# A change to a kernel

A Trainium2 kernel in Tile for eight cores. Each change is traced through the code before it is run; then its result is given, and at the end why.

## The inputs

From the reference program:

~~~python
kernel_name = 'mk_rec_standalone_d1_rec_r8_3a41ec'
~~~

The reference program's inputs, by name, type and shape, before any split over the cores:

~~~text
r_x: bfloat16 [512, 32, 128]
r_noise: bfloat16 [512, 32, 8]
L0_rec_ln1_w: bfloat16 [128]
L0_rec_ln1_b: bfloat16 [128]
L0_rec_ln2_w: bfloat16 [128]
L0_rec_ln2_b: bfloat16 [128]
L0_rec_Wq: bfloat16 [4, 128, 32]
L0_rec_Wk: bfloat16 [4, 128, 32]
L0_rec_Wv: bfloat16 [4, 128, 32]
L0_rec_Wo: bfloat16 [128, 128]
L0_rec_bo: bfloat16 [128]
L0_rec_Wr: bfloat16 [128, 8]
L0_rec_br: bfloat16 [8]
L0_rec_Wn: bfloat16 [128, 8]
L0_rec_bn: bfloat16 [8]
L0_rec_Wsk: bfloat16 [128, 1]
L0_rec_bsk: bfloat16 [1]
L0_rec_W1: bfloat16 [8, 128, 512]
L0_rec_b1: bfloat16 [8, 512]
L0_rec_W2: bfloat16 [8, 512, 128]
L0_rec_b2: bfloat16 [8, 128]
~~~

## The kernel

This version passes the check below.

~~~python
from concourse import mybir, bass
from concourse.kernels.custom_comms.mesh import tile_mesh_allgather_device
dt = mybir.dt
A = mybir.AluOpType
F = mybir.ActivationFunctionType
AX = mybir.AxisListType
BF, FP = dt.bfloat16, dt.float32
SH = ("core_a", "core_b", "hbm")
NW = 4
EPS = 1e-5
CAP = 192
NS = 8 * CAP
HC = NS // 2
H16, I32, U16 = dt.float16, dt.int32, dt.uint16
SCALE = 128.0 ** -0.5
def input_shard_spec():
    return {"r_x": (SH, None, None), "r_noise": (SH, None, None)}
def kernel(tc, ins, outs):
    nc = tc.nc
    L = lambda n: ins["L0_rec_" + n][:]
    with tc.tile_pool(name="const", bufs=1) as cp, \
         tc.tile_pool(name="work", bufs=2) as wp, \
         tc.tile_pool(name="psA", bufs=1, space=bass.MemoryType.PSUM) as psA, \
         tc.tile_pool(name="psB", bufs=4, space=bass.MemoryType.PSUM) as psB:
        nc.scalar.preload_act_table_set("natural_log_exp_and_others")
        x = cp.tile([128, NW, 4, 128], BF, name="x")
        xs = ins["r_x"].rearrange("b t c -> (b t) c").rearrange("(w p i) c -> p w i c", w=NW, p=128)
        for w in range(NW):
            nc.sync.dma_start(out=x[:, w], in_=xs[:, w])
        Wq = cp.tile([128, 4, 32], BF, name="Wq")
        Wk = cp.tile([128, 4, 32], BF, name="Wk")
        Wv = cp.tile([128, 4, 32], BF, name="Wv")
        for t, n in ((Wq, "Wq"), (Wk, "Wk"), (Wv, "Wv")):
            nc.scalar.dma_start(out=t[:], in_=L(n).rearrange("h c s -> c h s"))
        vec = cp.tile([128, 4], BF, name="vec")
        for j, n in enumerate(("ln1_w", "ln1_b", "ln2_w", "ln2_b")):
            nc.scalar.dma_start(out=vec[:, j:j + 1], in_=L(n).rearrange("(c o) -> c o", o=1))
        Wo = cp.tile([128, 128], BF, name="Wo")
        nc.scalar.dma_start(out=Wo[:], in_=L("Wo"))
        Wr = cp.tile([128, 17], BF, name="Wr")
        nc.scalar.dma_start(out=Wr[:, 0:8], in_=L("Wr"))
        nc.scalar.dma_start(out=Wr[:, 8:16], in_=L("Wn"))
        nc.scalar.dma_start(out=Wr[:, 16:17], in_=L("Wsk"))
        rows = cp.tile([1, 128 + 17], BF, name="rows")
        row = lambda n: L(n).rearrange("(o c) -> o c", o=1)
        nc.scalar.dma_start(out=rows[:, 0:128], in_=row("bo"))
        nc.scalar.dma_start(out=rows[:, 128:136], in_=row("br"))
        nc.scalar.dma_start(out=rows[:, 136:144], in_=row("bn"))
        nc.scalar.dma_start(out=rows[:, 144:145], in_=row("bsk"))
        noi = cp.tile([128, NW, 4, 8], BF, name="noi")
        nc.sync.dma_start(out=noi[:], in_=ins["r_noise"].rearrange("b t e -> (b t) e").rearrange("(w p i) e -> p w i e", w=NW, p=128))
        W1 = cp.tile([128, 8, 512], BF, name="W1")
        W2 = cp.tile([128, 8, 4, 128], BF, name="W2")
        nc.sync.dma_start(out=W1[:], in_=L("W1").rearrange("e c f -> c e f"))
        nc.sync.dma_start(out=W2[:], in_=L("W2").rearrange("e (k p) c -> p e k c", p=128))
        b1 = cp.tile([128, 8, 4], BF, name="b1")
        b2r = cp.tile([1, 8 * 128], BF, name="b2r")
        nc.sync.dma_start(out=b1[:], in_=L("b1").rearrange("e (k p) -> p e k", p=128), allow_slow_non_contiguous=True)
        nc.sync.dma_start(out=b2r[:], in_=L("b2").rearrange("(o e) c -> o (e c)", o=1))
        b2 = cp.tile([128, 8], BF, name="b2")
        nc.sync.dma_start(out=b2[:], in_=L("b2").rearrange("e c -> c e"), allow_slow_non_contiguous=True)
        b2f = cp.tile([128, 8], FP, name="b2f")
        nc.vector.tensor_copy(b2f[:], b2[:])
        vecf = cp.tile([128, 4], FP, name="vecf")
        nc.vector.tensor_copy(vecf[:], vec[:])
        b1f = cp.tile([128, 8, 4], FP, name="b1f")
        nc.vector.tensor_copy(b1f[:], b1[:])
        epst = cp.tile([128, 1], FP, name="epst")
        nc.gpsimd.memset(epst[:], EPS)
        ones = cp.tile([128, 128], BF, name="ones")
        nc.gpsimd.memset(ones[:], 1.0)
        ident = cp.tile([128, 128], BF, name="ident")
        nc.gpsimd.affine_select(out=ident[:], in_=ones[:], pattern=[[-1, 128]], compare_op=A.is_equal, fill=0.0, base=0, channel_multiplier=1)
        zer = cp.tile([128, 128], BF, name="zer")
        nc.gpsimd.memset(zer[:], 0.0)
        mask = cp.tile([128, 4, 32], BF, name="mask")
        for b in range(4):
            nc.gpsimd.affine_select(out=mask[b * 32:(b + 1) * 32], in_=zer[b * 32:(b + 1) * 32].rearrange("p (j k) -> p j k", j=4),
                                    pattern=[[0, 4], [-1, 32]], compare_op=A.is_ge, fill=-1e30, base=0, channel_multiplier=1)
        on16 = cp.tile([128, 128], H16, name="on16")
        nc.gpsimd.memset(on16[:], 1.0)
        id16 = ident
        tri = cp.tile([128, 128], BF, name="tri")
        nc.gpsimd.affine_select(out=tri[:], in_=ones[:], pattern=[[1, 128]], compare_op=A.is_gt, fill=0.0, base=0, channel_multiplier=-1)
        ioq = cp.tile([128, NS // 16], H16, name="ioq")
        nc.gpsimd.iota(ioq[:], [[1, NS // 16]], base=1, channel_multiplier=0, allow_small_or_imprecise_dtypes=True)
        ior = cp.tile([128, 16], H16, name="ior")
        nc.gpsimd.iota(ior[:], [[1, 16]], base=0, channel_multiplier=0, allow_small_or_imprecise_dtypes=True)
        tokc = cp.tile([128, 2, 4], H16, name="tokc")
        nc.gpsimd.iota(tokc[:], [[0, 2], [128, 4]], base=0, channel_multiplier=1, allow_small_or_imprecise_dtypes=True)
        ebase = cp.tile([128, 8], FP, name="ebase")
        nc.gpsimd.iota(ebase[:], [[CAP, 8]], base=16, channel_multiplier=0, allow_small_or_imprecise_dtypes=True)
        pidx = cp.tile([128, 1], I32, name="pidx")
        nc.gpsimd.iota(pidx[:], [[0, 1]], base=0, channel_multiplier=1)
        pr_i = cp.tile([128, 2], I32, name="pr_i")
        nc.vector.tensor_scalar(out=pr_i[:, 0:1], in0=pidx[:], scalar1=15, scalar2=None, op0=A.bitwise_and)
        nc.vector.tensor_scalar(out=pr_i[:, 1:2], in0=pidx[:], scalar1=4, scalar2=None, op0=A.logical_shift_right)
        pr_f = cp.tile([128, 2], FP, name="pr_f")
        nc.vector.tensor_copy(pr_f[:], pr_i[:])
        rep16 = cp.tile([128, 8, 16], H16, name="rep16")
        nc.vector.tensor_scalar(out=rep16[:], in0=ior[:].unsqueeze(1).broadcast_to([128, 8, 16]), scalar1=pr_f[:, 0:1], scalar2=None, op0=A.is_equal)
        bmask = cp.tile([128, 8], H16, name="bmask")
        nc.vector.tensor_scalar(out=bmask[:], in0=ior[:, 0:8], scalar1=pr_f[:, 1:2], scalar2=None, op0=A.is_equal)
        Mall = cp.tile([128, NW, 5, 8], BF, name="Mall")
        nc.gpsimd.memset(Mall[:], 0.0)
        Rall = cp.tile([128, NW, 5, 8], FP, name="Rall")
        x1all = cp.tile([128, NW, 4, 128], FP, name="x1all")
        nxall = cp.tile([128, NW, 512], BF, name="nxall")
        gall = cp.tile([128, NW, 2, 4], FP, name="gall")
        gov = cp.tile([128, NW, 2, 4], FP, name="gov")
        eall = cp.tile([128, NW, 2, 4, 8], FP, name="eall")
        mine = cp.tile([128, NW * 512], BF, name="mine")
        def layernorm(src, dst):
            st = wp.tile([128, 4, 6], FP, name="st")
            mv = wp.tile([128, 4, 2], FP, name="mv")
            for i in range(4):
                nc.vector.bn_stats(out=st[:, i], in_=src[:, i])
            for i in range(4):
                nc.vector.bn_aggr(out=mv[:, i], in_=st[:, i])
            rs = wp.tile([128, 4], FP, name="rs")
            nc.scalar.activation(rs[:], mv[:, :, 1], F.Ln, bias=epst[:])
            nc.scalar.activation(rs[:], rs[:], F.Exp, scale=-0.5)
            for i in range(4):
                nc.vector.tensor_scalar(out=dst[:, i], in0=src[:, i], scalar1=mv[:, i, 0:1], scalar2=rs[:, i:i + 1], op0=A.subtract, op1=A.mult)
        def transp(src, out, wcol, bcol, perm):
            p = psB.tile([128, 1024], BF, name="mmp")
            for i in range(4):
                nc.tensor.transpose(out=p[:, i * 128:(i + 1) * 128], in_=src[:, i], identity=ident[:])
            o = out.rearrange("c (q i) -> c i q", i=4) if perm else out.rearrange("c (i q) -> c i q", i=4)
            nc.scalar.activation(o, p[:, 0:512].rearrange("c (i q) -> c i q", i=4), F.Identity, bias=vecf[:, bcol:bcol + 1], scale=vecf[:, wcol:wcol + 1])
        def pre(w):
            ln = wp.tile([128, 4, 128], BF, name="ln")
            layernorm(x[:, w], ln)
            hT = wp.tile([128, 512], BF, name="hT")
            transp(ln, hT[:], 0, 1, True)
            qk = []
            for t, n in ((Wq, "qT"), (Wk, "kT")):
                p = psB.tile([128, 512], FP, name="mmp")
                nc.tensor.matmul(p[:], lhsT=t[:].rearrange("c h s -> c (h s)"), rhs=hT[:], start=True, stop=True)
                s = wp.tile([128, 512], BF, name=n)
                nc.scalar.activation(s[:], p[:], F.Copy)
                qk.append(s)
            qT, kT = qk
            pv = psB.tile([128, 512], FP, name="mmp")[:].rearrange("p (i c) -> p i c", i=4)
            for j in range(4):
                nc.tensor.matmul(pv[:, j], lhsT=hT[:, j * 128:(j + 1) * 128], rhs=Wv[:].rearrange("c h s -> c (h s)"), start=True, stop=True)
            v = wp.tile([128, 4, 128], BF, name="v")
            nc.scalar.activation(v[:], pv, F.Copy)
            sc = psA.tile([128, 4, 512], FP, name="att")
            for h in range(4):
                nc.tensor.matmul(sc[:, h, 0:128], lhsT=ident[:], rhs=mask[:].rearrange("p j k -> p (j k)"), start=True, stop=False, skip_group_check=True)
            for j in range(4):
                for b in range(4):
                    for h in range(4):
                        c = j * 128 + b * 32
                        nc.tensor.matmul(sc[b * 32:(b + 1) * 32, h, j * 32:(j + 1) * 32], lhsT=qT[h * 32:(h + 1) * 32, c:c + 32],
                                         rhs=kT[h * 32:(h + 1) * 32, c:c + 32], start=False, stop=True, skip_group_check=True, tile_position=(h * 32, b * 32))
            scv = sc[:, :, 0:128].rearrange("p h (j k) -> p h j k", j=4)
            mx = wp.tile([128, 4, 4], FP, name="mx")
            nc.vector.tensor_reduce(out=mx[:], in_=scv, axis=AX.X, op=A.max)
            dlt = wp.tile([128, 4, 4, 32], FP, name="dlt")
            nc.vector.tensor_tensor(out=dlt[:], in0=scv, in1=mx[:].unsqueeze(3).broadcast_to([128, 4, 4, 32]), op=A.subtract)
            pe = wp.tile([128, 4, 4, 32], BF, name="pe")
            nc.scalar.activation(pe[:], dlt[:], F.Exp, scale=SCALE)
            sm = wp.tile([128, 4, 4], FP, name="sm")
            nc.vector.tensor_reduce(out=sm[:], in_=pe[:], axis=AX.X, op=A.add)
            rc = wp.tile([128, 4, 4], BF, name="rc")
            with nc.allow_low_precision("softmax normaliser"):
                nc.vector.reciprocal(rc[:], sm[:])
            pn = wp.tile([128, 4, 4, 32], BF, name="pn")
            nc.gpsimd.tensor_tensor(out=pn[:], in0=pe[:], in1=rc[:].unsqueeze(3).broadcast_to([128, 4, 4, 32]), op=A.mult)
            pT = wp.tile([128, 4, 4, 32], BF, name="pT")
            nc.vector.transpose(out=pT[:].rearrange("p h j q -> p (h j q)"), in_=pn[:].rearrange("p h j q -> p (h j q)"))
            av = psA.tile([128, 4, 512], FP, name="att")
            for j in range(4):
                for h in range(4):
                    for b in range(4):
                        nc.tensor.matmul(av[h * 32:(h + 1) * 32, b, j * 32:(j + 1) * 32], lhsT=v[b * 32:(b + 1) * 32, j, h * 32:(h + 1) * 32],
                                         rhs=pT[b * 32:(b + 1) * 32, h, j], start=True, stop=True, skip_group_check=True, tile_position=(b * 32, h * 32))
            aT = wp.tile([128, 512], BF, name="aT")
            nc.scalar.activation(aT[:].rearrange("c (j b q) -> c b j q", j=4, b=4), av[:, :, 0:128].rearrange("c b (j q) -> c b j q", j=4), F.Copy)
            px = psB.tile([128, 512], FP, name="mmp")[:].rearrange("p (i c) -> p i c", i=4)
            nc.tensor.matmul(px, lhsT=ident[:], rhs=x[:, w], start=True, stop=False, skip_group_check=True)
            for i in range(4):
                nc.tensor.matmul(px[:, i], lhsT=ones[0:1, :], rhs=rows[:, 0:128], start=False, stop=False, skip_group_check=True)
                nc.tensor.matmul(px[:, i], lhsT=aT[:].rearrange("c (q i) -> c i q", i=4)[:, i], rhs=Wo[:], start=False, stop=True, skip_group_check=True)
            x1 = x1all[:, w]
            nc.scalar.activation(x1, px, F.Copy)
            ln2 = wp.tile([128, 4, 128], BF, name="ln")
            layernorm(x1, ln2)
            nxT = nxall[:, w]
            transp(ln2, nxT, 2, 3, False)
            pr = psB.tile([128, 512], FP, name="mmp")[:].rearrange("p (i c) -> p i c", i=4)
            for i in range(4):
                nc.tensor.matmul(pr[:, i, 0:17], lhsT=ones[0:1, :], rhs=rows[:, 128:145], start=True, stop=False, skip_group_check=True)
                nc.tensor.matmul(pr[:, i, 0:17], lhsT=nxT[:, i * 128:(i + 1) * 128], rhs=Wr[:], start=False, stop=True, skip_group_check=True)
            rt = wp.tile([128, 4, 17], FP, name="rt")
            nc.vector.tensor_copy(rt[:], pr[:, :, 0:17])
            t1 = wp.tile([128, 4, 8], FP, name="t1")
            nc.scalar.activation(t1[:], rt[:, :, 8:16], F.Abs)
            nc.scalar.activation(t1[:], t1[:], F.Exp, scale=-1.0)
            nc.scalar.activation(t1[:], t1[:], F.Ln, bias=1.0)
            ny = wp.tile([128, 4, 8], FP, name="ny")
            nc.vector.scalar_tensor_tensor(out=ny[:], in0=rt[:, :, 8:16], scalar=0.0, in1=t1[:], op0=A.max, op1=A.add)
            nc.vector.tensor_tensor(out=ny[:], in0=ny[:], in1=noi[:, w], op=A.mult)
            nc.vector.tensor_tensor(out=ny[:], in0=ny[:], in1=rt[:, :, 0:8], op=A.add)
            m1 = wp.tile([128, 4], FP, name="m1")
            m2 = wp.tile([128, 4], FP, name="m2")
            bc = lambda t: t[:].unsqueeze(2).broadcast_to([128, 4, 8])
            nc.vector.tensor_reduce(out=m1[:], in_=ny[:], axis=AX.X, op=A.max)
            E = eall[:, w]
            nc.vector.tensor_tensor(out=E[:, 0], in0=ny[:], in1=bc(m1), op=A.is_ge)
            nk = wp.tile([128, 4, 8], FP, name="nk")
            nc.vector.scalar_tensor_tensor(out=nk[:], in0=E[:, 0], scalar=-1e30, in1=ny[:], op0=A.mult, op1=A.add)
            nc.vector.tensor_reduce(out=m2[:], in_=nk[:], axis=AX.X, op=A.max)
            nc.vector.tensor_tensor(out=E[:, 1], in0=nk[:], in1=bc(m2), op=A.is_ge)
            ns = wp.tile([128, 4], FP, name="ns")
            nc.vector.tensor_scalar(out=ns[:], in0=rt[:, :, 16], scalar1=0.0, scalar2=None, op0=A.is_le)
            g = wp.tile([128, 2, 4], FP, name="g")
            d = wp.tile([128, 4], FP, name="d")
            nc.vector.tensor_tensor(out=d[:], in0=m2[:], in1=m1[:], op=A.subtract)
            nc.scalar.activation(d[:], d[:], F.Exp)
            s1 = wp.tile([128, 4], FP, name="s1")
            nc.vector.tensor_scalar(out=s1[:], in0=d[:], scalar1=1.0, scalar2=None, op0=A.add)
            nc.vector.reciprocal(s1[:], s1[:])
            nc.vector.tensor_tensor(out=g[:, 0], in0=ns[:], in1=s1[:], op=A.mult)
            nc.vector.tensor_tensor(out=g[:, 1], in0=g[:, 0], in1=d[:], op=A.mult)
            En = wp.tile([128, 2, 4, 8], FP, name="En")
            nc.vector.tensor_tensor(out=En[:], in0=E, in1=ns[:].unsqueeze(1).unsqueeze(3).broadcast_to([128, 2, 4, 8]), op=A.mult)
            nc.vector.tensor_tensor(out=Mall[:, w, 0:4], in0=En[:, 0], in1=En[:, 1], op=A.add)
            pk = psB.tile([128, 512], FP, name="mmp")
            pkv = pk[:, 0:40].rearrange("p (i e) -> p i e", i=5)
            nc.tensor.matmul(pkv, lhsT=tri[:], rhs=Mall[:, w], start=True, stop=False, skip_group_check=True)
            for i in range(4):
                nc.tensor.matmul(pkv[:, i + 1:5], lhsT=ones[:], rhs=Mall[:, w, i:i + 1].broadcast_to([128, 4 - i, 8]), start=False, stop=(i == 3), skip_group_check=True)
            R = Rall[:, w]
            nc.vector.tensor_copy(R, pkv)
            T = wp.tile([128, 4, 8], FP, name="T")
            nc.vector.tensor_tensor(out=T[:], in0=R[:, 0:4], in1=ebase[:].unsqueeze(1).broadcast_to([128, 4, 8]), op=A.add)
            nc.vector.scalar_tensor_tensor(out=T[:], in0=R[:, 0:4], scalar=float(CAP), in1=T[:], op0=A.is_lt, op1=A.mult)
            nc.vector.tensor_tensor(out=En[:], in0=En[:], in1=T[:].unsqueeze(1).broadcast_to([128, 2, 4, 8]), op=A.mult)
            sl = wp.tile([128, 2, 4], FP, name="sl")
            nc.vector.tensor_reduce(out=sl[:], in_=En[:], axis=AX.X, op=A.add)
            nc.vector.scalar_tensor_tensor(out=gall[:, w], in0=sl[:], scalar=0.0, in1=g[:], op0=A.is_gt, op1=A.mult)
            nc.vector.tensor_tensor(out=gov[:, w], in0=g[:], in1=gall[:, w], op=A.subtract)
            si = wp.tile([128, 2, 4], I32, name="si")
            nc.vector.tensor_copy(si[:], sl[:])
            qi = wp.tile([128, 2, 4], I32, name="qi")
            nc.vector.tensor_scalar(out=qi[:], in0=si[:], scalar1=4, scalar2=None, op0=A.logical_shift_right)
            nc.vector.tensor_scalar(out=si[:], in0=si[:], scalar1=15, scalar2=None, op0=A.bitwise_and)
            qf = wp.tile([128, 2, 4], H16, name="qf")
            rf = wp.tile([128, 2, 4], H16, name="rf")
            nc.vector.tensor_copy(qf[:], qi[:])
            nc.vector.tensor_copy(rf[:], si[:])
            Oq = wp.tile([128, 2, 4, NS // 16], H16, name="Oq")
            shp = [128, 2, 4, NS // 16]
            nc.vector.tensor_tensor(out=Oq[:], in0=ioq[:].unsqueeze(1).unsqueeze(1).broadcast_to(shp), in1=qf[:].unsqueeze(3).broadcast_to(shp), op=A.is_equal)
            Or = wp.tile([128, 2, 4, 16], H16, name="Or")
            shp = [128, 2, 4, 16]
            nc.vector.tensor_tensor(out=Or[:], in0=ior[:].unsqueeze(1).unsqueeze(1).broadcast_to(shp), in1=rf[:].unsqueeze(3).broadcast_to(shp), op=A.is_equal)
            Ow = wp.tile([128, 8, 8, 16], H16, name="Ow")
            shp = [128, 8, 8, 16]
            nc.vector.tensor_tensor(out=Ow[:], in0=Or[:].rearrange("p k i r -> p (k i) r").unsqueeze(2).broadcast_to(shp),
                                    in1=tokc[:].rearrange("p k i -> p (k i)").unsqueeze(2).unsqueeze(3).broadcast_to(shp), op=A.mult)
            slg = wp.tile([128, 2, 4], H16, name="slg")
            nc.vector.tensor_scalar(out=slg[:], in0=sl[:], scalar1=-16.0, scalar2=0.0, op0=A.add, op1=A.max)
            sb = wp.tile([128, 2, 4, 8], H16, name="sb")
            nc.vector.tensor_tensor(out=sb[:], in0=slg[:].unsqueeze(3).broadcast_to([128, 2, 4, 8]), in1=bmask[:].unsqueeze(1).unsqueeze(1).broadcast_to([128, 2, 4, 8]), op=A.mult)
            pi = psB.tile([128, 512], FP, name="mmp")
            rpl = rep16[:].rearrange("p a b -> p (a b)")
            nc.tensor.matmul(pi[:, 96:160], lhsT=rpl, rhs=sb[:].rearrange("p k i g -> p (k i g)"), start=True, stop=True, skip_group_check=True)
            for k in range(2):
                for i in range(4):
                    nc.tensor.matmul(pi[:, 0:NS // 16], lhsT=Ow[:, k * 4 + i].rearrange("p a b -> p (a b)"), rhs=Oq[:, k, i], start=(k + i == 0), stop=(k + i == 4), skip_group_check=True)
            ix = wp.tile([128, 176], U16, name="ix", bufs=4)
            nc.vector.memset(ix[:, 160:176], 0)
            nc.vector.tensor_copy(ix[:, 0:160], pi[:, 0:160])
            return ix
        def ffn(w, ix):
            xg = wp.tile([128, 2, HC], BF, name="xg")
            for k in range(2):
                nc.gpsimd.indirect_copy(xg[:, k].unsqueeze(2), nxall[:, w].unsqueeze(2), ix[:, k * HC // 16:(k + 1) * HC // 16], i_know_this_is_slow=True)
            y = wp.tile([128, NS], BF, name="y", bufs=4)
            for e in range(8):
                hh = wp.tile([128, 4, CAP], BF, name="hh")
                for k in range(4):
                    if k % 2 == 0:
                        p = psB.tile([128, 512], FP, name="mmp")
                    ps = p[:, k % 2 * 256:k % 2 * 256 + CAP]
                    nc.tensor.matmul(ps, lhsT=W1[:, e, k * 128:(k + 1) * 128], rhs=xg[:, e // 4, e % 4 * CAP:(e % 4 + 1) * CAP], start=True, stop=True, skip_group_check=True)
                    if k % 2:
                        nc.vector.tensor_scalar(out=hh[:, k], in0=ps, scalar1=b1f[:, e, k:k + 1], scalar2=0.0, op0=A.add, op1=A.max)
                    else:
                        nc.scalar.activation(hh[:, k], ps, F.Relu, bias=b1f[:, e, k:k + 1])
                py = psB.tile([128, 512], FP, name="mmp")
                for k in range(4):
                    nc.tensor.matmul(py[:, 0:CAP], lhsT=W2[:, e, k], rhs=hh[:, k], start=(k == 0), stop=(k == 3), skip_group_check=True)
                nc.scalar.activation(y[:, e * CAP:(e + 1) * CAP], py[:, 0:CAP], F.Identity, bias=b2f[:, e:e + 1])
            return y
        def combine(w, ix, y):
            yg = wp.tile([128, 2, 516], BF, name="yg")
            ov = mine[:].rearrange("p (w i c) -> p w i c", w=NW, i=4)
            for k in range(2):
                nc.gpsimd.indirect_copy(yg[:, k].unsqueeze(2), y[:].unsqueeze(2), ix[:, 96 + k * 32:96 + k * 32 + 33], i_know_this_is_slow=True)
                p = psB.tile([128, 1024], BF, name="mmp")
                for i in range(4):
                    nc.tensor.transpose(out=p[:, i * 128:(i + 1) * 128], in_=yg[:, k, i * 128:(i + 1) * 128], identity=ident[:])
                for i in range(4):
                    nc.vector.scalar_tensor_tensor(out=(x1all[:, w, i] if k == 0 else ov[:, w, i]), in0=p[:, i * 128:(i + 1) * 128], scalar=gall[:, w, k, i:i + 1], in1=x1all[:, w, i], op0=A.mult, op1=A.add)
        def dense(w):
            G = wp.tile([128, 4, 8], FP, name="G")
            t2 = wp.tile([128, 4, 8], FP, name="t2")
            nc.vector.tensor_tensor(out=G[:], in0=eall[:, w, 0], in1=gov[:, w, 0].unsqueeze(2).broadcast_to([128, 4, 8]), op=A.mult)
            nc.vector.tensor_tensor(out=t2[:], in0=eall[:, w, 1], in1=gov[:, w, 1].unsqueeze(2).broadcast_to([128, 4, 8]), op=A.mult)
            nc.vector.tensor_tensor(out=G[:], in0=G[:], in1=t2[:], op=A.add)
            for e in range(8):
                hh = wp.tile([128, 4, 512], BF, name="hh")
                for k in range(4):
                    p = psB.tile([128, 512], FP, name="mmp")
                    nc.tensor.matmul(p[:], lhsT=W1[:, e, k * 128:(k + 1) * 128], rhs=nxall[:, w], start=True, stop=True)
                    if k % 2:
                        nc.vector.tensor_scalar(out=hh[:, k], in0=p[:], scalar1=b1f[:, e, k:k + 1], scalar2=0.0, op0=A.add, op1=A.max)
                    else:
                        nc.scalar.activation(hh[:, k], p[:], F.Relu, bias=b1f[:, e, k:k + 1])
                py = psB.tile([128, 512], FP, name="mmp")[:].rearrange("p (i c) -> p i c", i=4)
                for i in range(4):
                    nc.tensor.matmul(py[:, i], lhsT=ones[0:1, :], rhs=b2r[:, e * 128:(e + 1) * 128], start=True, stop=False, skip_group_check=True)
                    for k in range(4):
                        nc.tensor.matmul(py[:, i], lhsT=hh[:, k, i * 128:(i + 1) * 128], rhs=W2[:, e, k], start=False, stop=(k == 3), skip_group_check=True)
                for i in range(4):
                    nc.vector.scalar_tensor_tensor(out=x1all[:, w, i], in0=py[:, i], scalar=G[:, i, e:e + 1], in1=x1all[:, w, i], op0=A.mult, op1=A.add)
        ix = {}
        y = {}
        ix[0] = pre(0)
        ix[1] = pre(1)
        y[0] = ffn(0, ix[0])
        ix[2] = pre(2)
        y[1] = ffn(1, ix[1])
        ix[3] = pre(3)
        flg = cp.tile([128, 1], FP, name="flg")
        flgi = cp.tile([128, 1], I32, name="flgi")
        nc.vector.tensor_reduce(out=flg[:], in_=Rall[:, :, 4], axis=AX.XY, op=A.max)
        nc.vector.tensor_copy(flgi[:], flg[:])
        rv = nc.values_load(flgi[0:1, 0:1])
        with tc.If(rv > CAP):
            for w in range(NW):
                dense(w)
        combine(0, ix[0], y[0])
        y[2] = ffn(2, ix[2])
        combine(1, ix[1], y[1])
        y[3] = ffn(3, ix[3])
        combine(2, ix[2], y[2])
        combine(3, ix[3], y[3])
        ev = cp.tile([128, 8, NW * 512], BF, name="ev")
        tile_mesh_allgather_device(tc, ev[:], mine[:], "R p f -> S p R f", replica_groups=[list(range(8))])
        of = outs[0].rearrange("b t c -> (b t) c").rearrange("(r w p i) c -> p r w (i c)", r=8, w=NW, p=128)
        for r in range(8):
            nc.sync.dma_start(out=of[:, r], in_=ev[:, r].rearrange("p (w f) -> p w f", w=NW))
~~~

## The check

Each version is built for the chip and then run in the instruction-level simulator with its race detector on. The run must end, and the outputs must be finite and agree with the reference within bounds. A version can fail by a data race, a semaphore race, a deadlock, NaN or inf, wrong values, a read of memory that it has not written, or a refusal by the build. The simulator fills memory that was never written with NaN and refuses most reads of bytes that still belong to an earlier tile. Tile gives a tile its slot at its first write; tiles of one tag take their slots in the order in which the code first writes them, while other ready work may be reordered; a deadlock over slots is found when the kernel is built.

## Change 1, to the kernel above

~~~diff
--- before.py
+++ after.py
@@ -8,8 +8,9 @@
 SH = ("core_a", "core_b", "hbm")
 NW = 4
 EPS = 1e-5
-CAP = 192
+CAP = 96
 NS = 8 * CAP
+NQ = NS // 16
 HC = NS // 2
 H16, I32, U16 = dt.float16, dt.int32, dt.uint16
 SCALE = 128.0 ** -0.5
@@ -268,13 +269,13 @@
             nc.vector.tensor_tensor(out=sb[:], in0=slg[:].unsqueeze(3).broadcast_to([128, 2, 4, 8]), in1=bmask[:].unsqueeze(1).unsqueeze(1).broadcast_to([128, 2, 4, 8]), op=A.mult)
             pi = psB.tile([128, 512], FP, name="mmp")
             rpl = rep16[:].rearrange("p a b -> p (a b)")
-            nc.tensor.matmul(pi[:, 96:160], lhsT=rpl, rhs=sb[:].rearrange("p k i g -> p (k i g)"), start=True, stop=True, skip_group_check=True)
+            nc.tensor.matmul(pi[:, NQ:NQ + 64], lhsT=rpl, rhs=sb[:].rearrange("p k i g -> p (k i g)"), start=True, stop=True, skip_group_check=True)
             for k in range(2):
                 for i in range(4):
                     nc.tensor.matmul(pi[:, 0:NS // 16], lhsT=Ow[:, k * 4 + i].rearrange("p a b -> p (a b)"), rhs=Oq[:, k, i], start=(k + i == 0), stop=(k + i == 4), skip_group_check=True)
             ix = wp.tile([128, 176], U16, name="ix", bufs=4)
-            nc.vector.memset(ix[:, 160:176], 0)
-            nc.vector.tensor_copy(ix[:, 0:160], pi[:, 0:160])
+            nc.vector.memset(ix[:, NQ + 64:NQ + 80], 0)
+            nc.vector.tensor_copy(ix[:, 0:NQ + 64], pi[:, 0:NQ + 64])
             return ix
         def ffn(w, ix):
             xg = wp.tile([128, 2, HC], BF, name="xg")
@@ -301,28 +302,28 @@
             yg = wp.tile([128, 2, 516], BF, name="yg")
             ov = mine[:].rearrange("p (w i c) -> p w i c", w=NW, i=4)
             for k in range(2):
-                nc.gpsimd.indirect_copy(yg[:, k].unsqueeze(2), y[:].unsqueeze(2), ix[:, 96 + k * 32:96 + k * 32 + 33], i_know_this_is_slow=True)
+                nc.gpsimd.indirect_copy(yg[:, k].unsqueeze(2), y[:].unsqueeze(2), ix[:, NQ + k * 32:NQ + k * 32 + 33], i_know_this_is_slow=True)
                 p = psB.tile([128, 1024], BF, name="mmp")
                 for i in range(4):
                     nc.tensor.transpose(out=p[:, i * 128:(i + 1) * 128], in_=yg[:, k, i * 128:(i + 1) * 128], identity=ident[:])
                 for i in range(4):
                     nc.vector.scalar_tensor_tensor(out=(x1all[:, w, i] if k == 0 else ov[:, w, i]), in0=p[:, i * 128:(i + 1) * 128], scalar=gall[:, w, k, i:i + 1], in1=x1all[:, w, i], op0=A.mult, op1=A.add)
-        def dense(w):
-            G = wp.tile([128, 4, 8], FP, name="G")
-            t2 = wp.tile([128, 4, 8], FP, name="t2")
+        def dense(w, fb):
+            G = fb[5]
+            t2 = fb[6]
             nc.vector.tensor_tensor(out=G[:], in0=eall[:, w, 0], in1=gov[:, w, 0].unsqueeze(2).broadcast_to([128, 4, 8]), op=A.mult)
             nc.vector.tensor_tensor(out=t2[:], in0=eall[:, w, 1], in1=gov[:, w, 1].unsqueeze(2).broadcast_to([128, 4, 8]), op=A.mult)
             nc.vector.tensor_tensor(out=G[:], in0=G[:], in1=t2[:], op=A.add)
             for e in range(8):
-                hh = wp.tile([128, 4, 512], BF, name="hh")
+                hh = fb[4]
                 for k in range(4):
-                    p = psB.tile([128, 512], FP, name="mmp")
+                    p = fb[k % 2]
                     nc.tensor.matmul(p[:], lhsT=W1[:, e, k * 128:(k + 1) * 128], rhs=nxall[:, w], start=True, stop=True)
                     if k % 2:
                         nc.vector.tensor_scalar(out=hh[:, k], in0=p[:], scalar1=b1f[:, e, k:k + 1], scalar2=0.0, op0=A.add, op1=A.max)
                     else:
                         nc.scalar.activation(hh[:, k], p[:], F.Relu, bias=b1f[:, e, k:k + 1])
-                py = psB.tile([128, 512], FP, name="mmp")[:].rearrange("p (i c) -> p i c", i=4)
+                py = fb[2 + e % 2][:].rearrange("p (i c) -> p i c", i=4)
                 for i in range(4):
                     nc.tensor.matmul(py[:, i], lhsT=ones[0:1, :], rhs=b2r[:, e * 128:(e + 1) * 128], start=True, stop=False, skip_group_check=True)
                     for k in range(4):
@@ -342,9 +343,11 @@
         nc.vector.tensor_reduce(out=flg[:], in_=Rall[:, :, 4], axis=AX.XY, op=A.max)
         nc.vector.tensor_copy(flgi[:], flg[:])
         rv = nc.values_load(flgi[0:1, 0:1])
+        fb = [psB.tile([128, 512], FP, name="mmp") for _ in range(4)]
+        fb += [cp.tile([128, 4, 512], BF, name="fbh"), cp.tile([128, 4, 8], FP, name="fbG"), cp.tile([128, 4, 8], FP, name="fbt")]
         with tc.If(rv > CAP):
             for w in range(NW):
-                dense(w)
+                dense(w, fb)
         combine(0, ix[0], y[0])
         y[2] = ffn(2, ix[2])
         combine(1, ix[1], y[1])
~~~

### Trace

1. Hunks in order.
 - Constants: `CAP = 96`, so NS = 768, HC = 384, and the new `NQ = NS // 16` = 48. This resizes `ioq`, `ebase`, `Oq`, `xg`, `hh` and `y`.
 - Index build: `pi` columns move from 96:160 to 48:112, and the `ix` memset moves to 112:128.
 - `combine`: the index slice becomes `NQ + k * 32`.
 - `dense(w, fb)`: G, t2, hh, p and py come from a list instead of the pools.
 - Call site: four `mmp` tiles in psB and three tiles in `cp` are created before `tc.If`.

2. Who writes `pi` and `ix`? The first matmul writes `pi[:, 48:112]` (64 columns, matching `sb` 2·4·8). The eight following write `pi[:, 0:48]`, with rhs `Oq[:, k, i]` of 48 columns. `start=(k + i == 0)` holds only on the first of the eight. Per the Trainium skill's PSUM page, that start clears bits for the whole bank but no data. Columns 48:112 belong to a finished group, so nothing is lost. The copy reads 0:112, all written. `ix` is 176 wide: 0:112 copied, 112:128 zeroed, 128:176 never written.

3. Does any read reach 128:176? In ffn, k=0 reads 0:24 and k=1 reads 24:48. That is 24·16 = 384 indices, equal to HC. In combine, k=0 reads 48:81. Columns 48:80 hold the 512 slots for k=0, and column 80 belongs to k=1, a valid index. k=1 reads 80:113, where column 112 is the zero from the memset. The output has 516 elements and 33·16 = 528 indices. No unwritten column is read. The start 24·2 = 48 bytes is aligned to the 2-byte element.

4. Do the slot numbers still agree? `ebase` is 16 + 96e. Expert 0 position 0 gives 16: q = 1, r = 0, matching `ioq` entry 0 (base 1). A middle case, e=3, R=50, gives 16+288+50 = 354: q = 22, r = 2, column 21, 21·16+2 = 338 = 3·96+50. The last, e=7, R=95, gives 783: q = 48, r = 15, column 47, index 767. `slg` subtracts 16 and also gives 767, inside `y` of 768. fp16 holds all of these exactly, and 511 for tokens too. Rounding in the H16 tiles is not an issue.

5. ffn shapes. `ps = p[:, k % 2 * 256:k % 2 * 256 + CAP]` gives 0:96 and 256:352 in one bank. `xg[:, e // 4, e % 4 * CAP:...]` for e=7 is xg[:, 1, 288:384], the end of HC. `py[:, 0:96]` and `y[:, 672:768]` fit. Every element of `xg`, `hh` and `y` is written before it is read.

6. What happens when a count exceeds 96? With 512 tokens per window and two choices over eight experts, the mean before skipping is 128, so the fallback may well run, depending on how many tokens `ns` removes. A token with R ≥ 96 gets T = 0, `sl` = 0, `qf` = 0, and no match in `ioq`. Its `slg` is max(-16, 0) = 0, so combine reads slot 0 of `y`. That value is finite and is weighted by `gall` = 0. `gov = g - gall` is then the full gate, and `dense` adds it. The two choices are treated separately by the k axis, so a token with one overflow gets one part from each path.

7. Does the flag catch each overflow? `Rall[:, :, 4]` is the window's total per expert, because row 4 of `Mall` is zero and each of the four ones-matmuls covers it. A count of 96 uses positions 0..95 and needs no fallback; 97 makes `rv > CAP` true. The condition and `is_lt` meet exactly. Partition 0 holds the same total as every other partition.

8. Is dense arithmetic still right over reused buffers? For w=0, e=0: k=0 writes fb[0] and ScalarE reads it; k=1 writes fb[1] and VectorE reads it; k=2 rewrites fb[0] after the read, an order that Tile's tracking of tile accesses places. py is fb[2], and for e=1 fb[3]. `hh` is single, so e=1's Relu must follow e=0's matmuls, again a tracked access to one tile. For w=3, e=7 py is fb[3]. In py each i opens with start=True and finishes its five matmuls before the next i clears the bank's bits, so no partial sum is overwritten. VectorE reads only one tensor from PSUM; in1 is SBUF.

9. Could the four long-lived `mmp` tiles starve? Tag `mmp` has bufs=4, each tile one bank; psA holds the other four banks. The slots are taken at first write, inside the If, in the order fb[0], fb[1], fb[2], fb[3]. Earlier holders (ffn(1), pre(3)) have their readers before the If: the last, pre(3)'s `pi`, is emptied by `tensor_copy(ix[:, 0:NQ + 64], ...)`. No dense matmul asks for a fifth slot. The next request is in combine(0), after the If, whose need is met when the fb tiles' last accesses are over. No cycle forms, because no fb access depends on combine. If one were reordered ahead, the tag order still puts combine's tile after fb[3].

10. Tiles created outside and first written inside the If: is any read without a write on the not-taken branch? All accesses to fb lie within `dense`, under the same condition, and combine writes its own transposes before reading them. `p = psB.tile([128, 1024], BF...)` is 2 KiB and its columns 0:512 are written. How Tile signals release past a skipped block is not in the printed lines; `x1all` already needs ordering across that block.

11. Space. `hh` in wp falls from 4096 to 768 bytes per buffer, and G and t2 leave wp. `cp` gains 4096 + 128 + 128 bytes. `y` and `xg` halve and `Oq` shrinks. The total drops.

12. Order of x1all: dense writes it before combine(0..3) read it, on tracked tiles; `ffn(2)` touches only nxall, ix and y. Dense's in-place update `in1=x1all, out=x1all` is elementwise at identical addresses.

13. Weighing: the sizing in terms of NQ is consistent, and the fallback is arithmetically complete, whether it runs or not. The riskiest new access is the first write of the fb banks inside the If, closed by the four-slot count and by no other `mmp` request in `dense`. The residue of doubt is how the builder treats a tile made outside and written only within a conditional block. The forecast is a pass.

Verdict before the run: it passes the check (chance of passing: 69 in 100).

### Result

The version passed the check.

## Why change 1 passed

A near version read memory that it had not written, or went out of bounds:

~~~text
concourse.bass_interp.WorkerFailure: Worker process crashed during simulation: 1 (exit code 1), 2 (exit code 1), 3 (exit code 1), 4 (exit code 1), 5 (exit code 1), 6 (exit code 1), 7 (exit code 1), 8 (exit code 1)
Worker 1 raised RuntimeError: Attempt to read data for psum tensor mmp_505 (id: 11) accessed memory that's potentially conflicting with
- mmp_395 (line 182, id: 7)
(The other workers' errors are in this exception's `raised`, and on stderr.)
~~~

From that version to this one (the hunks that bear on the fault; 3 others are left out):

~~~diff
--- before.py
+++ after.py
@@ -11,4 +11,5 @@
 CAP = 96
 NS = 8 * CAP
+NQ = NS // 16
 HC = NS // 2
 H16, I32, U16 = dt.float16, dt.int32, dt.uint16
@@ -269,11 +270,11 @@
             pi = psB.tile([128, 512], FP, name="mmp")
             rpl = rep16[:].rearrange("p a b -> p (a b)")
-            nc.tensor.matmul(pi[:, 96:160], lhsT=rpl, rhs=sb[:].rearrange("p k i g -> p (k i g)"), start=True, stop=True, skip_group_check=True)
+            nc.tensor.matmul(pi[:, NQ:NQ + 64], lhsT=rpl, rhs=sb[:].rearrange("p k i g -> p (k i g)"), start=True, stop=True, skip_group_check=True)
             for k in range(2):
                 for i in range(4):
                     nc.tensor.matmul(pi[:, 0:NS // 16], lhsT=Ow[:, k * 4 + i].rearrange("p a b -> p (a b)"), rhs=Oq[:, k, i], start=(k + i == 0), stop=(k + i == 4), skip_group_check=True)
             ix = wp.tile([128, 176], U16, name="ix", bufs=4)
-            nc.vector.memset(ix[:, 160:176], 0)
-            nc.vector.tensor_copy(ix[:, 0:160], pi[:, 0:160])
+            nc.vector.memset(ix[:, NQ + 64:NQ + 80], 0)
+            nc.vector.tensor_copy(ix[:, 0:NQ + 64], pi[:, 0:NQ + 64])
             return ix
         def ffn(w, ix):
@@ -302,5 +303,5 @@
             ov = mine[:].rearrange("p (w i c) -> p w i c", w=NW, i=4)
             for k in range(2):
-                nc.gpsimd.indirect_copy(yg[:, k].unsqueeze(2), y[:].unsqueeze(2), ix[:, 96 + k * 32:96 + k * 32 + 33], i_know_this_is_slow=True)
+                nc.gpsimd.indirect_copy(yg[:, k].unsqueeze(2), y[:].unsqueeze(2), ix[:, NQ + k * 32:NQ + k * 32 + 33], i_know_this_is_slow=True)
                 p = psB.tile([128, 1024], BF, name="mmp")
                 for i in range(4):
~~~

The place most likely to break is the width of the index copy. With `CAP = 96`, `NS // 16` is 48, so the accumulating matmuls write `pi[:, 0:48]`. `pi[:, NQ:NQ + 64]` puts the slot columns at 48:112, next to them, so `tensor_copy(ix[:, 0:NQ + 64], pi[:, 0:NQ + 64])` reads only written columns. `ix[:, NQ + 64:NQ + 80]` zeroes the column 112 that `combine` reads last.

The near version kept `pi[:, 96:160]` and copied `pi[:, 0:160]`, leaving 48:96 unwritten. The message names `mmp_505` against `mmp_395`, without the reading instruction. Line 182 is the line that creates `px` (the hunk header puts `pi` at line 269, 87 lines below it), so `mmp_395` is `px` and `mmp_505` is `pi`, whose only reader is the copy: in `pre`, `px`, the transpose tile, `pr`, `pk` and `pi` follow each other, so with bufs=4 `pi` takes the bank of `px`, whose 512 columns were all written. The rule, from the check and the message, is that most reads of bytes still belonging to an earlier tile are refused, this copy's among them.

At `CAP = 192`, `NS // 16` was 96, so the literals 96 and 160 met exactly. In the near version `ffn` and `combine` use no index column in 48:96, so on a chip the stale values would likely go unused (not run).

The trace in hindsight. The forecast was right. Step 2 decided it: 0:48 and 48:112 are both written and the copy stops at 112; step 3 closes the reads of `ix`. Two slips, neither of which moves the verdict. In step 1: "This resizes `ioq`, `ebase`"; `ebase` stays [128, 8], and only the step between its values changes from 192 to 96. In step 12, `ffn(2)` does not touch "only nxall, ix and y": it also writes `xg`, `hh` and `mmp` tiles and reads the weights and biases, though never `x1all`. The other counts recompute: 24·16 = 384, 33·16 = 528, slot 783 to index 767, five matmuls per `i`, 4096 to 768 bytes.
Steps 9, 10 and 13 rest in part on unseen builder behaviour for tiles first written inside `tc.If`. The pass settles that the build accepts it; whether the fallback ran is not shown. Step 13 ranked that access riskiest, while the near run failed at the copy closed in step 2.

To carry over. When a constant that sizes part of a PSUM tile changes, recompute every literal column offset in that tile and compare the copied range with the union of the ranges its matmuls write; a gap that the slot's earlier tile wrote still belongs to that tile.
